# A change to a kernel

A Trainium2 kernel in raw Bass. Each change is traced through the code before it is run; then its result is given, and at the end why.

## The inputs

From the reference program:

~~~python
kernel_name = 'mk_hybrid_d1_jaxref_r4_a3fcd7'
~~~

The reference program's inputs, by name, type and shape:

~~~text
L0_attn_a_hidden_states: float32 [8, 512, 256]
L0_attn_a_Wq: float32 [256, 256]
L0_attn_a_bq: float32 [256]
L0_attn_a_Wk: float32 [256, 256]
L0_attn_a_bk: float32 [256]
L0_attn_a_Wv: float32 [256, 256]
L0_attn_a_bv: float32 [256]
L0_attn_a_Wo: float32 [256, 256]
L0_attn_a_bo: float32 [256]
L0_attn_b_conv_w: float32 [256, 1, 4]
L0_attn_b_conv_b: float32 [256]
L0_attn_b_x_proj_dt_w: float32 [64, 256]
L0_attn_b_dt_proj_w: float32 [256, 64]
L0_attn_b_dt_proj_b: float32 [256]
L0_attn_b_B_proj_w: float32 [16, 256]
L0_attn_b_C_proj_w: float32 [16, 256]
L0_attn_b_A_log: float32 [256, 16]
L0_attn_b_D_param: float32 [256]
L0_ffn_router_w: float32 [256, 8]
L0_ffn_w1: float32 [8, 256, 512]
L0_ffn_w3: float32 [8, 256, 512]
L0_ffn_w2: float32 [8, 512, 256]
~~~

## The kernel

This version passes the check below. Parts that the changes do not touch are left out, as marked.

~~~python
from contextlib import ExitStack
import concourse.bass as bass
from concourse import mybir
F32 = mybir.dt.float32
BF16 = mybir.dt.bfloat16
I32 = mybir.dt.int32
ALU = mybir.AluOpType
ACT = mybir.ActivationFunctionType
AX = mybir.AxisListType
P = 128
B, S, H = 8, 512, 256
NH, HD = 16, 16
T = B * S
NT = T // P
QT = S // P
HC = H // P
E, F = 8, 512
# ... lines 18 to 21 left out
KROWS = len(PAIRS) * HD
MROWS = KROWS + SPLITS
ROUTED = 2 * T
CAP = T + P
MTILES = ROUTED // P + E - 1
MTILES += MTILES % 2
# ... lines 28 to 34 stand in the diff
BIG = 3.0e38
LN_EXP = 'natural_log_exp_and_others'
MAGIC = 12582912.0
CF_ID, CF_TRI, CF_ONE = 0, P, 2 * P
CF_IOTA = 3 * P
CF_FRESH = CF_IOTA + QT * E
# ... lines 41 to 43 left out
CF_N = CF_TB + MTILES * E
CB_ID, CB_MT, CB_MR, CB_SEL = 0, 128, 256, 384
CB_N = CB_SEL + BCR * P
def rows(v, n):
    return v.rearrange("(a n) -> a n", a=1).to_broadcast([P, n])
def build_attention(nc, sems, x, cf, cb, d, eps, way):
    ident = cf[:, CF_ID:CF_ID + P]
    ident_b = cb[:, CB_ID:CB_ID + P]
    mask_t = cb[:, CB_MT:CB_MT + P]
    mask_r = cb[:, CB_MR:CB_MR + P]
# ... lines 54 to 56 left out
    with ExitStack() as ctx:
        def sb(name, shape, dt=F32):
            return ctx.enter_context(nc.sbuf_tensor(name, shape, dt))
        def ps(name, shape):
            return ctx.enter_context(nc.psum_tensor(name, shape, F32))
        used = []
        def sem(name):
            used.append(sems.enter_context(nc.semaphore(name)))
# ... lines 65 to 69 left out
        stats = sb("at_stats", [P, QT, 6])
# ... lines 71 to 73 left out
        pause = sb("at_pause", [P, 1])
# ... lines 75 to 133 left out
        way.begin(sems, ctx, [misc[1], misc[0]], misc[0], attnT)
        def schedule(eng, norm, project, values, maxima, attend):
            for b in range(2):
                norm(b)
                project(b, b)
                values(b, b)
                if b == 0:
                    maxima(0, 0)
            attend(0, 0, True, True)
            with eng.Fori(0, (B - 4) // 2) as it:
                for par in range(2):
                    attend(2 * it + 1 + par, 1 - par, True, True)
            attend(B - 3, 1, True, True)
            attend(B - 2, 0, True, False)
            attend(B - 1, 1, False, False)
# ... lines 149 to 157 left out
        block = ctx.enter_context(nc.Block())
        @block.sync
        def _(sp):
# ... lines 161 to 163 left out
            sp.dma_start(vbias[:, :], rows(d["bv"], H)).then_inc(w_in, 16)
            sp.dma_start(obias[:, :], rows(d["bo"], H)).then_inc(w_in, 16)
# ... lines 166 to 172 left out
            def stack(b, par):
                written, used = 16 * (b + 1), NH * (b - 1)
                sp.compute_val(used)
                sp.wait_ge(parts_out, written)
                if not isinstance(b, int) or b >= 2:
                    sp.wait_ge(pv_done, used)
# ... lines 179 to 223 left out
        def _(act):
            def norm(b):
                act.wait_ge(var_ready, b + 1)
                nc.scalar.activation(lnvar[:, :], mv[:, :, 1], ACT.Ln, bias=eps[:, 0:1]).then_inc(ln_done, 1)
# ... lines 228 to 296 left out
        def _(dve):
# ... lines 298 to 306 left out
            def normalize(b):
                dve.wait_ge(rstd_ready, b + 1)
                if not isinstance(b, int) or b >= 1:
                    dve.wait_ge(xT_psum, HC * b)
                for i in range(QT):
                    last = nc.vector.tensor_scalar(xh[:, i, :], x[:, QT * b + i, :], mv[:, i, 0:1], rstd[:, i:i + 1],
                                                   ALU.subtract, ALU.mult)
                last.then_inc(xh_ready, 1)
            def values(b, par):
                if not isinstance(b, int) or b >= 2:
                    dve.wait_ge(pv_done, NH * (b - 1))
                for n in range(2):
                    dve.wait_ge(v_psum, 2 * b + n + 1)
                    nc.vector.tensor_tensor(
# ... lines 321 to 323 left out
                        ALU.add).then_inc(v_evac, 1)
# ... lines 325 to 347 left out
            def group(b, g):
# ... lines 349 to 355 left out
                nc.vector.tensor_tensor(a, o[:, :, :, 0:HD],
                                        recip[:, g % 2].rearrange("p i (h a) -> p i h a", a=1).to_broadcast([P, QT, 4, HD]),
                                        ALU.mult).then_inc(o_read, 1)
            def attend(b, par, nxt, more):
# ... lines 360 to 381 left out
                for n in range(2):
# ... lines 383 to 385 left out
                    nc.vector.tensor_tensor(xb, xb, pair, ALU.add).then_inc(wo_evac, 1)
                    dve.wait_ge(wo_evac, 2 * b + n + 1)
                    nc.vector.tensor_tensor(
                        xb, xb, obias[:, :].rearrange("p (a e) -> p a e", a=1).to_broadcast([P, 2, H]),
                        ALU.add).then_inc(wo_sum, 1)
# ... lines 391 to 400 left out
            dve.wait_ge(wo_sum, 2 * B)
# ... lines 402 to 406 left out
        def _(pe):
# ... lines 408 to 503 left out
            def attend(b, par, nxt, more):
                pe.wait_ge(m_stacked, 16 * SPLITS * (b + 1))
                for h in range(NH):
# ... lines 507 to 524 left out
                    if not isinstance(b, int) or b >= 1:
# ... lines 526 to 532 left out
                        if h == 13:
                            pe.wait_ge(way.placed, b)
# ... lines 535 to 559 left out
            pe.wait_ge(way.router_in, 16)
            schedule(pe, norm, project, values, maxima, attend)
            pe.wait_ge(wo_evac, 2 * B)
# ... lines 563 to 566 left out
class Router:
    CHOOSE, PLACE = 12, 9
    def __init__(self, nc, keep_sems, keep, tag, x, cf, eps, zero, xs, scattered):
        def sb(name, shape, dt=F32):
            return keep.enter_context(nc.sbuf_tensor(f"{tag}_{name}", shape, dt))
        self.tag, self.zero, self.scattered = tag, zero, scattered
        self.router = sb("router", [P, HC, E])
        self.slots = [sb(f"slots{c}", [P, NT], I32) for c in range(2)]
        self.weights = [sb(f"weights{c}", [P, NT]) for c in range(2)]
# ... lines 576 to 580 left out
        self.router_in, self.step_end, self.pads_ready, self.gap_ready, self.ratio_ready = (
            keep_sems.enter_context(nc.semaphore(f"{tag}_{name}"))
            for name in ("router_in", "step_end", "pads_ready", "gap_ready", "ratio_ready"))
        self.nc, self.x, self.eps, self.xs = nc, x, eps, xs
        self.ident = cf[:, CF_ID:CF_ID + P]
        self.earlier = cf[:, CF_TRI:CF_TRI + P]
# ... lines 587 to 591 left out
        self.tiles = cf[:, CF_TB:CF_TB + MTILES * E].rearrange("p (t e) -> p t e", e=E)
    def begin(self, sems, ctx, turn_banks, logit_bank, xT=None):
        nc = self.nc
        def sb(name, shape, dt=F32):
            return ctx.enter_context(nc.sbuf_tensor(f"{self.tag}_{name}", shape, dt))
        def sem(name):
            self.used.append(sems.enter_context(nc.semaphore(f"{self.tag}_{name}")))
            return self.used[-1]
        self.used = []
        self.turn_banks, self.logit_bank = turn_banks, logit_bank
        self.stats_ = sb("stats", [P, QT, 6])
# ... lines 603 to 605 left out
        self.pause = sb("pause", [P, 1])
# ... lines 607 to 613 left out
        self.both = sb("both", [P, QT, E])
        self.total = sb("total", [P, E, QT])
        self.run = sb("run", [P, E, QT])
        self.place_ = sb("place", [P, QT, E])
# ... lines 618 to 628 left out
        self.step = sem("step")
        self.both_ready = sem("both_ready")
        self.counted = sem("counted")
        self.placed = sem("placed")
        self.slot_ready = sem("slot_ready")
        self.xh_free = sem("xh_free")
    def end(self, ctx):
        nc = self.nc
        def sb(name, shape, dt=F32):
            return ctx.enter_context(nc.sbuf_tensor(f"{self.tag}_{name}", shape, dt))
# ... lines 639 to 648 left out
    def start_dve(self, dve):
        nc = self.nc
        nc.vector.tensor_copy(self.free[:, :], self.region).then_inc(self.step_end, 1)
        dve.wait_ge(self.step_end, 1)
    def stats(self, dve, r):
        nc = self.nc
        for i in range(QT):
            last = nc.vector.bn_stats(self.stats_[:, i, :], self.x[:, QT * r + i, :])
        last.then_inc(self.stat_done, 1)
        dve.wait_ge(self.stat_done, r + 1)
        nc.vector.memset(self.pause[:, :], 0.0)
        for i in range(QT):
            last = nc.vector.bn_aggr(self.mv[:, i, :], self.stats_[:, i, :])
        last.then_inc(self.var_ready, 1)
    def normalize(self, dve, r, par):
        nc = self.nc
        dve.wait_ge(self.rstd_ready, r + 1)
        dve.wait_ge(self.xh_free, r + 1)
        for i in range(QT):
            last = nc.vector.tensor_scalar(self.xh[par][:, i, :], self.x[:, QT * r + i, :], self.mv[:, i, 0:1],
                                           self.rstd[:, i:i + 1], ALU.subtract, ALU.mult)
        last.then_inc(self.xh_ready, 1)
    def _then(self, dve, ins, r, k):
        ins.then_inc(self.step, 1)
        dve.wait_ge(self.step, (self.CHOOSE + self.PLACE) * r + k + 1)
    def choose(self, dve, r):
# ... lines 675 to 694 left out
        nc.vector.tensor_tensor(self.both[:, :, :], self.hot[0][:, :, :], self.hot[1][:, :, :], ALU.add).then_inc(self.both_ready, 1)
        nc.vector.tensor_tensor(self.gap[:, bass.ds(QT * r, QT)], self.top[1][:, :], self.top[0][:, :],
                                ALU.subtract).then_inc(self.gap_ready, 1)
    def place(self, dve, r, par):
# ... lines 699 to 715 left out
        ins.then_inc(self.placed, 1)
        dve.wait_ge(self.placed, r + 1)
# ... lines 718 to 724 left out
    def finish_dve(self, dve):
        nc = self.nc
        done = 1
        def then(ins):
# ... lines 729 to 731 left out
            dve.wait_ge(self.step_end, done)
# ... lines 733 to 752 left out
        then(nc.vector.scalar_tensor_tensor(out=self.delta[:, E - 1:E], in0=self.ends[:, E - 1:E], scalar=-float(ROUTED),
                                            in1=self.delta[:, E - 1:E], op0=ALU.add, op1=ALU.add))
# ... lines 755 to 762 left out
    def inv_std(self, act, r):
        nc = self.nc
        act.wait_ge(self.var_ready, r + 1)
        nc.scalar.activation(self.lnvar[:, :], self.mv[:, :, 1], ACT.Ln, bias=self.eps[:, 0:1]).then_inc(self.ln_done, 1)
        act.wait_ge(self.ln_done, r + 1)
        nc.scalar.activation(self.rstd[:, :], self.lnvar[:, :], ACT.Exp, scale=-0.5).then_inc(self.rstd_ready, 1)
    def turned_out(self, act, r):
        for c in range(HC):
            act.wait_ge(self.turned, HC * r + c + 1)
            self.nc.scalar.copy(self.xT[:, c, :], self.turn_banks[c][:, :]).then_inc(self.xT_ready, 1)
    def finish_act(self, act):
        act.wait_ge(self.gap_ready, B)
        self.nc.scalar.activation(self.gap[:, :], self.gap[:, :], ACT.Exp).then_inc(self.ratio_ready, 1)
    def turn(self, pe, r, par):
        pe.wait_ge(self.xh_ready, r + 1)
        for c in range(HC):
            for i in range(QT):
                last = self.nc.tensor.transpose(self.turn_banks[c][:, i * P:(i + 1) * P], self.xh[par][:, i, c * P:(c + 1) * P],
                                                self.ident)
            last.then_inc(self.turned, 1)
    def logits(self, pe, r):
        pe.wait_ge(self.xT_ready, HC * (r + 1))
        for i in range(QT):
            for c in range(HC):
                last = self.nc.tensor.matmul(self.logit_bank[:, i * E:(i + 1) * E], self.xT[:, c, i * P:(i + 1) * P],
                                             self.router[:, c, :], start=c == 0, stop=c == HC - 1)
        last.then_inc(self.routed, 1)
    def count(self, pe, r):
        pe.wait_ge(self.both_ready, r + 1)
        b = self.both[:, :, :].rearrange("p t e -> p (t e)")
        self.nc.tensor.matmul(self.logit_bank[:, 128:128 + QT * E], self.earlier, b, start=True, stop=True)
        self.nc.tensor.matmul(self.logit_bank[:, 256:256 + QT * E], self.ones, b, start=True, stop=True).then_inc(self.counted, 1)
    def _tick(self, n):
        return self.nc.gpsimd.tensor_tensor(self.tick[:, n:n + 1], self.part, self.part, ALU.mult)
    def start_pool(self, pool):
        for i in range(2):
            self._tick(1).then_inc(self.xh_free, 1)
            pool.wait_ge(self.xh_free, i + 1)
    def scatter(self, pool, r, par):
        pool.wait_ge(self.slot_ready, r + 1)
        self._tick(0)
        for c in range(2):
            for i in range(QT):
                pool.indirect_dma_start(out=self.xs, out_offset=bass.IndirectOffsetOnAxis(ap=self.slot_now[par][:, c, i:i + 1], axis=0),
                                        in_=self.xh[par][:, i, :], in_offset=None).then_inc(self.scattered, 16)
        pool.wait_ge(self.scattered, 16 * 2 * QT * (r + 1))
        self._tick(1).then_inc(self.xh_free, 1)
        pool.wait_ge(self.xh_free, r + 3)
    def finish_pool(self, pool):
        pool.wait_ge(self.pads_ready, 1)
        for e in range(E):
# ... lines 814 to 870 stand in the diff
    with ExitStack() as ctx:
        def sb(name, shape, dt=F32):
            return ctx.enter_context(nc.sbuf_tensor(f"{tag}_{name}", shape, dt))
        def ps(name, shape):
            return ctx.enter_context(nc.psum_tensor(f"{tag}_{name}", shape, F32))
        def sem(name):
            return sems.enter_context(nc.semaphore(f"{tag}_{name}"))
        xin = sb("xin", [P, LB, H])
# ... lines 879 to 882 left out
        yo = sb("yo", [P, LB, H])
        xT_p = ps("xT_p", [P, 512])
        gate_p = [ps(f"gate_p{i}", [P, F]) for i in range(2)]
        up_p = [ps(f"up_p{i}", [P, F]) for i in range(2)]
        hT_p = ps("hT_p", [P, FC, P])
        out_p = [ps(f"out_p{i}", [P, 512]) for i in range(2)]
# ... lines 889 to 903 left out
        block = ctx.enter_context(nc.Block())
        @block.sync
        def _(sp):
            for e in range(E):
                if e:
                    sp.wait_ge(w_in, 48 * e)
                for w, w_dram in zip(weights, weights_in):
                    sp.dma_start(w[:, e], w_dram[e].rearrange("(c p) f -> p c f", p=P)).then_inc(w_in, 16)
        @block.gpsimd
        def _(pool):
            for n in range(LB):
                pool.dma_start(xin[:, n, :], rows_of(pool, xs, n)).then_inc(loaded[n], 16)
            with pool.Fori(0, MTILES // LB - 1) as it:
                for n in range(LB):
                    pool.wait_ge(x_turned, LB * it + n + 1)
                    pool.dma_start(xin[:, n, :], rows_of(pool, xs, LB * it + n + LB)).then_inc(loaded[n], 16)
                    pool.wait_ge(y_ready, LB * it + n + 1)
                    pool.dma_start(ys_t[LB * it + n], yo[:, n, :]).then_inc(stored[n], 16)
            for n in range(LB):
                t = MTILES - LB + n
                pool.wait_ge(y_ready, t + 1)
                pool.dma_start(ys_t[t], yo[:, n, :]).then_inc(stored[n], 16)
            for n in range(LB):
                pool.wait_ge(stored[n], 16 * (MTILES // LB))
# ... lines 928 to 947 left out
        def _(dve):
            def put_out(it, t, par, n):
                dve.wait_ge(out_done, t + 1)
                nc.vector.tensor_copy(yo[:, n, :], out_p[par][:, 0:H]).then_inc(y_ready, 1)
            def gated(t, par):
                dve.wait_ge(up_done, t + 1)
                dve.wait_ge(silu_done, t + 1)
                nc.vector.tensor_tensor(hid[par][:, :], gate[par][:, :], up_p[par][:, :], ALU.mult).then_inc(hid_ready, 1)
# ... lines 956 to 959 left out
            def round_(it):
                for n in range(LB):
                    gated(LB * it + n, n % 2)
                    m = (n - 1) % LB
                    if n:
                        dve.wait_ge(stored[m], 16 * it)
                    elif not isinstance(it, int):
                        dve.wait_ge(stored[m], 16 * (it - 1))
# ... lines 968 to 971 left out
            dve.wait_ge(stored[LB - 1], 16 * (MTILES // LB - 1))
            put_out(0, MTILES - 1, (MTILES - 1) % 2, LB - 1)
        @block.tensor
        def _(pe):
# ... lines 976 to 1015 left out
            def round_(it):
                for n in range(LB):
                    t = LB * it + n
                    turn_h(t, n % 2)
                    gate_up(t + 1, (n + 1) % 2)
                    turn_x(t + 2, n % 2, (n + 2) % LB, it + (n + 2) // LB)
                    down(t, n % 2)
            round_(0)
            with pe.Fori(1, MTILES // LB - 1) as it:
                round_(it)
            for t in range(MTILES - LB, MTILES):
                turn_h(t, t % 2)
                if t + 1 < MTILES:
                    gate_up(t + 1, (t + 1) % 2)
# ... lines 1030 to 1071 stand in the diff
        def sb(name, shape, dt=F32):
            return ctx.enter_context(nc.sbuf_tensor(f"ma_{name}", shape, dt))
        def ps(name, shape):
            return ctx.enter_context(nc.psum_tensor(f"ma_{name}", shape, F32))
        def sem(name):
            return sems.enter_context(nc.semaphore(f"ma_{name}"))
# ... lines 1078 to 1080 left out
        wdt2 = sb("wdt2", [RANK, H])
# ... lines 1082 to 1086 left out
        stats = sb("stats", [P, QT, 6])
# ... lines 1088 to 1090 left out
        pause = sb("pause", [P, 1])
# ... lines 1092 to 1111 left out
        pp = [ps(f"pp{i}", [P, 512]) for i in range(2)]
# ... lines 1113 to 1132 left out
        z_read = sem("z_read")
# ... lines 1134 to 1141 left out
        dA_ready = sem("dA_ready")
        dBx_ready = sem("dBx_ready")
        scanned = sem("scanned")
        hC_ready = sem("hC_ready")
        summed = sem("summed")
        y_ready = sem("y_ready")
# ... lines 1148 to 1153 stand in the diff
                    norm[n](b, b)
                if b == 0:
                    for n in sorted(prepare):
                        prepare[n](0, 0)
            start()
            states(0, 0, True, True)
            with eng.Fori(0, (B - 4) // 2) as it:
                for par in range(2):
                    states(2 * it + 1 + par, 1 - par, True, True)
            states(B - 3, 1, True, True)
            states(B - 2, 0, True, False)
            states(B - 1, 1, False, False)
        def between(n, b, par, nxt, more, norm, prepare):
            if nxt and n in prepare:
                prepare[n](b + 1, 1 - par)
            if more and n in norm:
                norm[n](b + 2, par)
        block = ctx.enter_context(nc.Block())
        @block.sync
        def _(sp):
            by_half = "(c p) n -> p c n"
            sp.dma_start(convw[:, :, :], d["conv_w"].rearrange(by_half, p=P)).then_inc(w_in, 16)
            sp.dma_start(convb[:, :], d["conv_b"]).then_inc(w_in, 16)
            sp.dma_start(wdt[:, :, :], d["x_proj_dt_w"].rearrange(by_half, p=P)).then_inc(w_in, 16)
            sp.dma_start(wdt2[:, :], d["dt_proj_w"]).then_inc(w_in, 16)
            sp.dma_start(dtb[:, :], d["dt_proj_b"]).then_inc(w_in, 16)
            sp.dma_start(wbc[:, :, :], d["BC_proj_w"].rearrange(by_half, p=P)).then_inc(w_in, 16)
            sp.dma_start(A[:, :, :], d["A_log"].rearrange(by_half, p=P)).then_inc(w_in, 16)
            sp.dma_start(D[:, :], d["D_param"]).then_inc(w_in, 16)
        @block.gpsimd
        def _(pool):
            def soft(b, par):
# ... lines 1186 to 1193 left out
                nc.gpsimd.tensor_tensor(mag[:, :, :], mag[:, :, :], ez[:, :, :], ALU.add).then_inc(soft_step, 1)
                pool.wait_ge(soft_step, 3 * b + 3)
                nc.gpsimd.tensor_tensor(dt[par][:, :, :], mag[:, :, :], pos[:, :, :], ALU.add).then_inc(dt_ready, 1)
                pool.wait_ge(dt_ready, b + 1)
                nc.gpsimd.tensor_tensor(dtx[par][:, :, :], dt[par][:, :, :], xc[par][:, :, :], ALU.mult).then_inc(dtx_ready, 1)
            def split(b, par):
                pool.wait_ge(bc_copied, b + 1)
                nc.gpsimd.tensor_tensor(bc32[:, :], bc32[:, :], bcs[par][:, :], ALU.subtract).then_inc(bc_rest1, 1)
                pool.wait_ge(bc_part2, b + 1)
                r = slice(2 * BCR, 3 * BCR)
                nc.gpsimd.tensor_tensor(bcs[par][r], bc32[r], bcs[par][r], ALU.subtract).then_inc(bc_ready, 1)
                pool.wait_ge(bc_ready, b + 1)
            prepare = {0: split, 1: soft}
# ... lines 1207 to 1213 stand in the diff
            act.wait_ge(w_in, 16 * NW)
            nc.scalar.activation(A[:, :, :], A[:, :, :], ACT.Exp).then_inc(a_exp, 1)
            def inv_std(b, par):
                act.wait_ge(var_ready, b + 1)
                nc.scalar.activation(lnvar[:, :], mv[:, :, 1], ACT.Ln, bias=eps[:, 0:1]).then_inc(ln_done, 1)
                act.wait_ge(ln_done, b + 1)
                nc.scalar.activation(rstd[:, :], lnvar[:, :], ACT.Exp, scale=-0.5).then_inc(rstd_ready, 1)
            def turn(b, par):
                for c in range(HC):
                    act.wait_ge(turned, HC * b + c + 1)
                    nc.scalar.copy(xp[:, c, TAPS - 1:], pp[c][:, :]).then_inc(xp_ready, 1)
            def conv(b, par):
                if not isinstance(b, int) or b >= 2:
                    act.wait_ge(y_ready, b - 1)
                    act.wait_ge(dtx_ready, b - 1)
                for c in range(HC):
                    act.wait_ge(conv_done, HC * b + c + 1)
                    nc.scalar.activation(xc[par][:, c, :], pp[c][:, :], ACT.Silu, bias=convb[:, c:c + 1]).then_inc(xc_ready, 1)
                nc.scalar.preload_act_table_set(LN_EXP)
            def low_rank(b, par):
                act.wait_ge(low_done, b + 1)
                nc.scalar.copy(low[:, :], pp[0][0:RANK, :]).then_inc(low_ready, 1)
# ... lines 1236 to 1241 left out
                nc.scalar.copy(bc32[:, :], pp[1][0:SPLITS * BCR, :]).then_inc(bc_copied, 1)
# ... lines 1243 to 1246 left out
            def softplus(b, par):
                if not isinstance(b, int) or b >= 1:
                    act.wait_ge(dt_ready, b)
                for c in range(HC):
                    act.wait_ge(z_done, HC * b + c + 1)
                    nc.scalar.activation(mag[:, c, :], pp[c][:, :], ACT.Abs, bias=dtb[:, c:c + 1])
                    nc.scalar.activation(pos[:, c, :], pp[c][:, :], ACT.Relu, bias=dtb[:, c:c + 1]).then_inc(z_read, 1)
                act.wait_ge(z_read, HC * (b + 1))
# ... lines 1255 to 1259 left out
            norm = {14: inv_std}
            prepare = {4: turn, 7: conv, 9: low_rank, 10: second_part, 11: softplus}
            def states(b, par, nxt, more):
                act.wait_ge(dt_ready, b + 1)
                for n in range(NS):
                    g = NS * b + n
                    if n >= 2 or not isinstance(b, int) or b >= 1:
                        act.wait_ge(scanned, g - 1)
                    for c in range(HC):
# ... lines 1269 to 1276 stand in the diff
            for i in range(2):
                nc.vector.memset(dA[i][:, :, 0:1], 0.0)
            dve.wait_ge(w_in, 16 * NW)
            for c in range(HC):
                for k in range(TAPS):
                    nc.vector.tensor_scalar(taps[:, c, k, :], ident, convw[:, c, k:k + 1], None, ALU.mult)
# ... lines 1283 to 1288 stand in the diff
                dve.wait_ge(stat_done, b + 1)
                nc.vector.memset(pause[:, :], 0.0)
                for i in range(QT):
                    last = nc.vector.bn_aggr(mv[:, i, :], stats[:, i, :])
                last.then_inc(var_ready, 1)
            def normalize(b, par):
                dve.wait_ge(rstd_ready, b + 1)
                if not isinstance(b, int) or b >= 1:
                    dve.wait_ge(turned, HC * b)
                for i in range(QT):
                    last = nc.vector.tensor_scalar(xh[:, i, :], x[:, QT * b + i, :], mv[:, i, 0:1], rstd[:, i:i + 1],
                                                   ALU.subtract, ALU.mult)
                last.then_inc(xh_ready, 1)
            norm = {11: norm_stats, 15: normalize}
            def both(bank):
                return bank[:, :].rearrange("p (a t) -> p a t", a=1).to_broadcast([P, HC, S])
            def drive(b, par, n):
# ... lines 1306 to 1309 left out
                nc.vector.tensor_tensor(dBx[n % 2][:, :, :], dtx[par][:, :, :], both(bB[n % 2]), ALU.mult).then_inc(dBx_ready, 1)
            def scan(b, par, n):
# ... lines 1312 to 1315 left out
                nc.vector.tensor_tensor_scan(hs[n % 2][:, :, :].rearrange(flat), dA[n % 2][:, :, :].rearrange(flat),
                                             dBx[n % 2][:, :, :].rearrange(flat), 0.0, ALU.mult, ALU.add).then_inc(scanned, 1)
            def read(b, par, n):
# ... lines 1319 to 1321 left out
                if n >= 2 or not isinstance(b, int) or b >= 1:
                    dve.wait_ge(summed, g - 1)
                nc.vector.tensor_tensor(hC[n % 2][:, :, :], hs[n % 2][:, :, :], both(bC[n % 2]), ALU.mult).then_inc(hC_ready, 1)
            def start():
                drive(0, 0, 0)
                scan(0, 0, 0)
            def states(b, par, nxt, more):
                for n in range(NS):
                    if n:
                        drive(b, par, n)
# ... lines 1332 to 1337 stand in the diff
                if not isinstance(b, int) or b >= 1:
                    dve.wait_ge(y_turned, HC * b)
                for c in range(HC):
                    last = nc.vector.scalar_tensor_tensor(out=yT[:, c, :], in0=xc[par][:, c, :], scalar=D[:, c:c + 1],
                                                          in1=yp[:, c, :], op0=ALU.mult, op1=ALU.add)
                last.then_inc(y_ready, 1)
                if nxt:
                    scan(b + 1, 1 - par, 0)
                for c in range(HC):
# ... lines 1347 to 1353 stand in the diff
                pe.wait_ge(xh_ready, b + 1)
                if not isinstance(b, int) or b >= 2:
                    pe.wait_ge(y_added, HC * (b - 1))
                elif b == 1:
                    pe.wait_ge(z_read, HC)
                for c in range(HC):
                    for i in range(QT):
                        last = nc.tensor.transpose(pp[c][:, i * P:(i + 1) * P], xh[:, i, c * P:(c + 1) * P], ident)
                    last.then_inc(turned, 1)
            def conv(c):
                def step(b, par):
                    pe.wait_ge(xp_ready, HC * (b + 1))
                    for k in range(TAPS):
                        last = nc.tensor.matmul(pp[c][:, :], taps[:, c, k, :], xp[:, c, k:k + S], start=k == 0, stop=k == TAPS - 1)
                    last.then_inc(conv_done, 1)
                return step
# ... lines 1370 to 1377 left out
            def zed(b, par):
                pe.wait_ge(low_ready, b + 1)
                pe.wait_ge(bc_copied, b + 1)
                for c in range(HC):
                    nc.tensor.matmul(pp[c][:, :], wdt2[:, c * P:(c + 1) * P], low[:, :], start=True, stop=True).then_inc(z_done, 1)
            prepare = {1: turn, 4: conv(0), 5: conv(1), 7: low_rank, 9: zed}
            def spread(b, par, n):
# ... lines 1385 to 1391 left out
                if n >= 2 or not isinstance(b, int) or b >= 1:
                    pe.wait_ge(hC_ready, g - 1)
                sel = cb[0:SPLITS * BCR, CB_SEL + (NS + n) * P:CB_SEL + (NS + n + 1) * P]
                nc.tensor.matmul(bC[n % 2][:, :], sel, bcs[par][:, :], start=True, stop=True).then_inc(spread_C, 1)
            def add_up(b, par, n):
                g = NS * b + n
                pe.wait_ge(hC_ready, g + 1)
                if n == 0 and (not isinstance(b, int) or b >= 1):
# ... lines 1400 to 1402 left out
                last.then_inc(summed, 1)
            def states(b, par, nxt, more):
                for n in range(NS):
                    if n < NS - 1:
                        spread(b, par, n + 1)
                    elif nxt:
# ... lines 1409 to 1428 stand in the diff
        w1 = sb("w1", [P, E, HC, F])
        w3 = sb("w3", [P, E, HC, F])
        w2 = sb("w2", [P, E, FC, H])
        w_in = sems.enter_context(nc.semaphore(f"{tag}_w_in"))
        way.end(ctx)
        with nc.Block() as block:
            @block.vector
            def _(dve):
                way.finish_dve(dve)
            @block.scalar
            def _(act):
                nc.scalar.preload_act_table_set(LN_EXP)
                way.finish_act(act)
            @block.gpsimd
# ... lines 1443 to 1449 stand in the diff
    x_out = out.rearrange("b s h -> (b s) h").rearrange(token_major, p=P)
    xs = nc.dram_tensor("expert_rows_in", [ROWS, H], F32).ap()
    ys = nc.dram_tensor("expert_rows_out", [MTILES * P, H], F32).ap()
    with ExitStack() as sems, ExitStack() as ctx:
        x = ctx.enter_context(nc.sbuf_tensor("x", [P, NT, H], F32))
        cf = ctx.enter_context(nc.sbuf_tensor("cf", [P, CF_N], F32))
        cb = ctx.enter_context(nc.sbuf_tensor("cb", [P, CB_N], BF16))
        eps = ctx.enter_context(nc.sbuf_tensor("eps", [P, 1], F32))
        zero = ctx.enter_context(nc.sbuf_tensor("zero", [P, 1, H], F32))
        x_loaded = sems.enter_context(nc.semaphore("x_loaded"))
        zeroed = sems.enter_context(nc.semaphore("zeroed"))
        cleared = sems.enter_context(nc.semaphore("cleared"))
        pool_dmas = [(sems.enter_context(nc.semaphore(f"scattered_{tag}")),
                      [sems.enter_context(nc.semaphore(f"stored_{tag}_{i}")) for i in range(LB)],
                      [sems.enter_context(nc.semaphore(f"fetched_{tag}_{i}")) for i in range(RB)]) for tag in ("f1", "f2")]
        with nc.Block() as block:
            @block.sync
            def _(sp):
                sp.dma_start(x[:, :, :], x_in).then_inc(x_loaded, 16)
                sp.dma_start(cf[:, :], cf_in).then_inc(x_loaded, 16)
                sp.dma_start(cb[:, :], cb_in).then_inc(x_loaded, 16)
                sp.wait_ge(zeroed, 1)
                sp.dma_start(xs[E * CAP:ROWS].rearrange(token_major, p=P),
                             zero[:, :, :].to_broadcast([P, SPARE, H])).then_inc(cleared, 16)
                sp.wait_ge(x_loaded, 48)
            @block.vector
            def _(dve):
                nc.vector.memset(eps[:, :], EPS)
# ... lines 1478 to 1507 stand in the diff
    cf[:, CF_ID:CF_ID + P] = np.eye(P)
    cf[:, CF_TRI:CF_TRI + P] = i[:, None] < i[None, :]
    cf[:, CF_ONE:CF_ONE + P] = 1
    cf[:, CF_IOTA:CF_IOTA + QT * E] = np.tile(np.arange(E) - E, QT)
    cf[:, CF_FRESH:CF_FRESH + QT * E] = np.tile(np.arange(QT) > 0, E)
    cf[:, CF_REGION:CF_REGION + E] = np.arange(E) * CAP
    cf[:, CF_PART] = i
    cf[:, CF_TB:CF_TB + MTILES * E] = np.repeat(np.arange(MTILES) * P, E)
    cb = np.zeros((P, CB_N), bf16)
    cb[:, CB_ID:CB_ID + P] = np.eye(P)
    cb[:, CB_MT:CB_MT + P] = np.where(i[:, None] > i[None, :], MASKED, 0)
    cb[:, CB_MR:CB_MR + P] = np.where(i[None, :] > i[:, None], MASKED, 0)
    for r in range(BCR):
        for s in range(SPLITS):
            cb[s * BCR + r, CB_SEL + r * P:CB_SEL + (r + 1) * P] = 1
    return cf, cb
def kernel(**inputs):
# ... lines 1525 to 1532 left out
    at = {k: a["L0_attn_a_" + k] for k in ("Wq", "bq", "Wk", "bk", "Wv", "bv", "Wo", "bo")}
    ma = {k: a["L0_attn_b_" + k] for k in ("conv_w", "conv_b", "x_proj_dt_w", "dt_proj_w", "dt_proj_b",
                                           "B_proj_w", "C_proj_w", "A_log", "D_param")}
    cf, cb = _tables(_np, _ml.bfloat16)
    attention = {k: at[k].T for k in ("Wq", "Wk", "Wv", "Wo")}
    attention.update(bqk=_np.concatenate([at["bq"], at["bk"]]).reshape(2 * HC, P).T, bv=at["bv"], bo=at["bo"])
# ... lines 1539 to 1547 left out
    def dram(name, v):
        v = _np.ascontiguousarray(v)
        arrays[f"in_{name}_dram"] = v
        return nc.dram_tensor(f"in_{name}_dram", v.shape, _mybir.dt.from_np(v.dtype), kind="ExternalInput").ap()
    hidden_in = dram("hidden", a["L0_attn_a_hidden_states"])
    cf_in, cb_in = dram("cf", cf), dram("cb", cb)
    attention_in = {k: dram(k, v) for k, v in attention.items()}
    mamba_in = {k: dram(k, v) for k, v in mamba.items()}
    ffn_in = [dram(k, v) for k, v in ffn.items()]
# ... lines 1557 to 1560 left out
~~~

## The check

Each version is built for the chip and then run in the instruction-level simulator with its race detector on. The run must end, and the outputs must be finite and agree with the reference within bounds. A version can fail by a data race, a semaphore race, a deadlock, NaN or inf, wrong values, a read of memory that it has not written, or a refusal by the build. The simulator fills memory that was never written with NaN and refuses most reads of bytes that still belong to an earlier tile. The race detector takes semaphore waits and drains, with what follows from them, as order. Queue order serves between TensorE's matmuls and transposes, except in the row-tile case below; on another engine it does not order a compute instruction's write after an earlier compute instruction's read, whatever the distance. It also counts as data races, when nothing orders them, two engines on one PSUM bank and 32-partition quadrant, reads included; two matmuls from different row tiles of one tiling mode into one bank and quadrant; and two Pool instructions in which different Q7 cores both read or both write the same 16 partitions, the cores being counted from each operand's start partition. A wait on an engine's compute instruction covers its earlier compute instructions. Most reads of SBUF or PSUM bytes last written under another tensor's name are refused, padding included.

## Change 1, to the kernel above

~~~diff
--- before.py
+++ after.py
@@ -28,7 +28,7 @@
 SPARE = MTILES - ROUTED // P
 ROWS = E * CAP + SPARE * P
 LB = 4
-RB = 4
+RB = 8
 NS, RANK, TAPS = 16, 64, 4
 BCR = 2 * NS
 MASKED = -1e30
@@ -814,57 +814,6 @@
             pool.indirect_dma_start(out=self.xs, out_offset=bass.IndirectOffsetOnAxis(ap=self.pads[:, e:e + 1], axis=0),
                                     in_=self.zero[:, 0, :], in_offset=None).then_inc(self.scattered, 16)
         pool.wait_ge(self.scattered, 16 * (2 * NT + E))
-def build_route(nc, sems, way):
-    with ExitStack() as ctx:
-        def ps(name):
-            return ctx.enter_context(nc.psum_tensor(f"{way.tag}_{name}", [P, 512], F32))
-        way.begin(sems, ctx, [ps(f"turn{c}") for c in range(HC)], ps("logits"))
-        block = ctx.enter_context(nc.Block())
-        def pipeline(eng, first, step, last):
-            first(0, 0)
-            with eng.Fori(0, (B - 2) // 2) as it:
-                for par in range(2):
-                    step(2 * it + par, par)
-            step(B - 2, 0)
-            last(B - 1, 1)
-        @block.scalar
-        def _(act):
-            def first(r, par):
-                way.inv_std(act, r)
-                way.turned_out(act, r)
-            nc.scalar.preload_act_table_set(LN_EXP)
-            pipeline(act, first, lambda r, par: first(r + 1, 1 - par), lambda r, par: None)
-        @block.tensor
-        def _(pe):
-            pe.wait_ge(way.router_in, 16)
-            def first(r, par):
-                way.turn(pe, r, par)
-                way.logits(pe, r)
-            def step(r, par):
-                way.turn(pe, r + 1, 1 - par)
-                way.count(pe, r)
-                pe.wait_ge(way.placed, r + 1)
-                way.logits(pe, r + 1)
-            pipeline(pe, first, step, lambda r, par: way.count(pe, r))
-        @block.vector
-        def _(dve):
-            def first(r, par):
-                way.stats(dve, r)
-                way.normalize(dve, r, par)
-            def step(r, par):
-                way.stats(dve, r + 1)
-                way.choose(dve, r)
-                way.normalize(dve, r + 1, 1 - par)
-                way.place(dve, r, par)
-            def last(r, par):
-                way.choose(dve, r)
-                way.place(dve, r, par)
-            way.start_dve(dve)
-            pipeline(dve, first, step, last)
-        @block.gpsimd
-        def _(pool):
-            way.start_pool(pool)
-            pipeline(pool, lambda r, par: None, lambda r, par: way.scatter(pool, r, par), lambda r, par: way.scatter(pool, r, par))
 def build_experts(nc, sems, tag, cf, weights, weights_in, w_in, xs, ys, tile_expert, tile_row, stored):
     ident = cf[:, CF_ID:CF_ID + P]
     w1, w3, w2 = weights
@@ -1030,42 +979,50 @@
                 if t + 2 < MTILES:
                     turn_x(t + 2, t % 2, (t + 2) % LB, (t + 2) // LB)
                 down(t, t % 2)
-def build_combine(nc, sems, tag, x, ys, slots, weights, fetched, out=None):
+class Gather:
+    def __init__(self, nc, sems, ctx, tag, x, ys, way, fetched):
+        self.nc, self.x, self.ys, self.way, self.fetched = nc, x, ys, way, fetched
+        self.got = ctx.enter_context(nc.sbuf_tensor(f"{tag}_got", [P, RB, 2, H], F32))
+        self.first = sems.enter_context(nc.semaphore(f"{tag}_first"))
+        self.added = sems.enter_context(nc.semaphore(f"{tag}_added"))
+    def fetch(self, pool, tiles):
+        for t in tiles:
+            if t >= RB:
+                pool.wait_ge(self.added, t - RB + 1)
+            for c in range(2):
+                pool.indirect_dma_start(out=self.got[:, t % RB, c, :], out_offset=None, in_=self.ys,
+                                        in_offset=bass.IndirectOffsetOnAxis(ap=self.way.slots[c][:, t:t + 1], axis=0)
+                                        ).then_inc(self.fetched[t % RB], 16)
+    def add(self, dve, tiles):
+        for t in tiles:
+            dve.wait_ge(self.fetched[t % RB], 32 * (t // RB + 1))
+            self.nc.vector.scalar_tensor_tensor(out=self.x[:, t, :], in0=self.got[:, t % RB, 0, :],
+                                                scalar=self.way.weights[0][:, t:t + 1], in1=self.x[:, t, :],
+                                                op0=ALU.mult, op1=ALU.add).then_inc(self.first, 1)
+        for t in tiles:
+            dve.wait_ge(self.first, t + 1)
+            self.nc.vector.scalar_tensor_tensor(out=self.x[:, t, :], in0=self.got[:, t % RB, 1, :],
+                                                scalar=self.way.weights[1][:, t:t + 1], in1=self.x[:, t, :],
+                                                op0=ALU.mult, op1=ALU.add).then_inc(self.added, 1)
+def build_combine(nc, sems, tag, x, ys, way, fetched, out):
     with ExitStack() as ctx:
-        got = ctx.enter_context(nc.sbuf_tensor(f"{tag}_got", [P, RB, 2, H], F32))
-        first = sems.enter_context(nc.semaphore(f"{tag}_first"))
-        added = sems.enter_context(nc.semaphore(f"{tag}_added"))
+        gather = Gather(nc, sems, ctx, tag, x, ys, way, fetched)
         written = sems.enter_context(nc.semaphore(f"{tag}_written"))
         block = ctx.enter_context(nc.Block())
         @block.gpsimd
         def _(pool):
-            for t in range(NT):
-                if t >= RB:
-                    pool.wait_ge(added, t - RB + 1)
-                for c in range(2):
-                    pool.indirect_dma_start(out=got[:, t % RB, c, :], out_offset=None, in_=ys,
-                                            in_offset=bass.IndirectOffsetOnAxis(ap=slots[c][:, t:t + 1], axis=0)
-                                            ).then_inc(fetched[t % RB], 16)
+            gather.fetch(pool, range(NT))
         @block.vector
         def _(dve):
-            with dve.Fori(0, NT // RB) as it:
-                for n in range(RB):
-                    t = RB * it + n
-                    dve.wait_ge(fetched[n], 32 * (it + 1))
-                    nc.vector.scalar_tensor_tensor(out=x[:, t, :], in0=got[:, n, 0, :], scalar=weights[0][:, bass.ds(t, 1)],
-                                                   in1=x[:, t, :], op0=ALU.mult, op1=ALU.add).then_inc(first, 1)
-                    dve.wait_ge(first, t + 1)
-                    nc.vector.scalar_tensor_tensor(out=x[:, t, :], in0=got[:, n, 1, :], scalar=weights[1][:, bass.ds(t, 1)],
-                                                   in1=x[:, t, :], op0=ALU.mult, op1=ALU.add).then_inc(added, 1)
-        if out is not None:
-            @block.sync
-            def _(sp):
-                with sp.Fori(0, NT // RB) as it:
-                    first, done = RB * it, RB * it + RB
-                    sp.wait_ge(added, done)
-                    sp.dma_start(out[:, bass.ds(first, RB), :], x[:, bass.ds(first, RB), :]).then_inc(written, 16)
-                sp.wait_ge(written, 16 * (NT // RB))
-def build_mamba(nc, sems, x, cf, cb, d, eps):
+            for t in range(NT):
+                gather.add(dve, [t])
+        @block.sync
+        def _(sp):
+            for t in range(0, NT, 2):
+                sp.wait_ge(gather.added, t + 2)
+                sp.dma_start(out[:, t:t + 2, :], x[:, t:t + 2, :]).then_inc(written, 16)
+            sp.wait_ge(written, 16 * (NT // 2))
+def build_mamba(nc, sems, x, cf, cb, d, eps, ys, way1, fetched, way2):
     ident = cf[:, CF_ID:CF_ID + P]
     ones = cf[:, CF_ONE:CF_ONE + 1].rearrange("p (a t) -> p a t", a=1).to_broadcast([P, HC, S])
     with ExitStack() as ctx:
@@ -1148,6 +1105,8 @@
         y_turned = sem("y_turned")
         y_added = sem("y_added")
         NW = 8
+        gather = Gather(nc, sems, ctx, "f1", x, ys, way1, fetched)
+        way2.begin(sems, ctx, pp, pp[0])
         def schedule(eng, norm, prepare, start, states):
             for b in range(2):
                 for n in sorted(norm):
@@ -1207,7 +1166,12 @@
             def states(b, par, nxt, more):
                 for n in range(2):
                     between(n, b, par, nxt, more, {}, prepare)
-            schedule(pool, {}, prepare, lambda: None, states)
+                if not isinstance(b, int) or b >= 1:
+                    way2.scatter(pool, b - 1, 1 - par)
+            way2.start_pool(pool)
+            gather.fetch(pool, range(2 * QT))
+            schedule(pool, {}, prepare, lambda: gather.fetch(pool, range(2 * QT, NT)), states)
+            way2.scatter(pool, B - 1, (B - 1) % 2)
         @block.scalar
         def _(act):
             nc.scalar.preload_act_table_set(LN_EXP)
@@ -1269,8 +1233,15 @@
                         last = nc.scalar.activation(dA[n % 2][:, c, 1:], dt[par][:, c, 1:], ACT.Exp, scale=A[:, c, n:n + 1])
                     last.then_inc(dA_ready, 1)
                     between(n, b, par, nxt, more, norm, prepare)
+                    if not isinstance(b, int) or b >= 1:
+                        if n == 5:
+                            way2.inv_std(act, b - 1)
+                        if n == 13:
+                            way2.turned_out(act, b - 1)
             act.wait_ge(setup, 1)
             schedule(act, norm, prepare, lambda: None, states)
+            way2.inv_std(act, B - 1)
+            way2.turned_out(act, B - 1)
         @block.vector
         def _(dve):
             nc.vector.memset(xp[:, :, 0:TAPS - 1], 0.0)
@@ -1283,6 +1254,8 @@
             dve.wait_ge(a_exp, 1)
             nc.vector.tensor_scalar(A[:, :, :], A[:, :, :], -1.0, None, ALU.mult).then_inc(setup, 1)
             def norm_stats(b, par):
+                if isinstance(b, int) and b == 2:
+                    dve.wait_ge(gather.added, NT - 2)
                 for i in range(QT):
                     last = nc.vector.bn_stats(stats[:, i, :], x[:, QT * b + i, :])
                 last.then_inc(stat_done, 1)
@@ -1332,6 +1305,22 @@
                         scan(b, par, n)
                     read(b, par, n)
                     between(n, b, par, nxt, more, norm, {})
+                    if isinstance(b, int) and b == 0:
+                        if n < 12:
+                            gather.add(dve, range(2 * QT + 2 * n, 2 * QT + 2 * n + 2))
+                        else:
+                            dve.wait_ge(gather.added, NT)
+                    else:
+                        if n == 3:
+                            dve.wait_ge(y_added, HC * b)
+                            nc.vector.memset(pause[:, :], 0.0)
+                            way2.stats(dve, b - 1)
+                        if n == 6:
+                            way2.normalize(dve, b - 1, 1 - par)
+                        if n == 14:
+                            way2.choose(dve, b - 1)
+                        if n == 15:
+                            way2.place(dve, b - 1, 1 - par)
                 if nxt:
                     drive(b + 1, 1 - par, 0)
                 dve.wait_ge(summed, NS * (b + 1))
@@ -1347,7 +1336,15 @@
                     dve.wait_ge(y_turned, HC * b + c + 1)
                     xb = x[:, bass.ds(QT * b, QT), c * P:(c + 1) * P]
                     nc.vector.tensor_tensor(xb, xb, pp[c][:, :].rearrange("p (i e) -> p i e", i=QT), ALU.add).then_inc(y_added, 1)
+            way2.start_dve(dve)
+            gather.add(dve, range(2 * QT))
+            dve.wait_ge(gather.added, 2 * QT)
             schedule(dve, norm, {}, start, states)
+            dve.wait_ge(y_added, HC * B)
+            way2.stats(dve, B - 1)
+            way2.normalize(dve, B - 1, (B - 1) % 2)
+            way2.choose(dve, B - 1)
+            way2.place(dve, B - 1, (B - 1) % 2)
         @block.tensor
         def _(pe):
             def turn(b, par):
@@ -1409,20 +1406,35 @@
                         spread(b + 1, 1 - par, 0)
                     add_up(b, par, n)
                     between(n, b, par, nxt, more, {}, prepare)
+                    if not isinstance(b, int) or b >= 1:
+                        if n == 12:
+                            if nxt:
+                                pe.wait_ge(z_read, HC * (b + 2))
+                            else:
+                                pe.wait_ge(y_added, HC * b)
+                            way2.turn(pe, b - 1, 1 - par)
+                        if n == 13:
+                            way2.logits(pe, b - 1)
+                        if n == 14:
+                            way2.count(pe, b - 1)
                 pe.wait_ge(y_ready, b + 1)
-                if nxt:
+                if isinstance(b, int) and b == 0:
                     pe.wait_ge(z_read, HC * (b + 2))
                 else:
-                    pe.wait_ge(y_added, HC * b)
+                    pe.wait_ge(way2.placed, b)
                 for c in range(HC):
                     for i in range(QT):
                         last = nc.tensor.transpose(pp[c][:, i * P:(i + 1) * P], yT[:, c, i * P:(i + 1) * P], ident)
                     last.then_inc(y_turned, 1)
             pe.wait_ge(w_in, 16 * NW)
+            pe.wait_ge(way2.router_in, 16)
             pe.wait_ge(setup, 1)
             schedule(pe, {}, prepare, lambda: spread(0, 0, 0), states)
-def build_ffn(nc, sems, tag, x, cf, weights_in, xs, ys, way, pool_dmas, out=None):
-    _, stored, fetched = pool_dmas
+            pe.wait_ge(y_added, HC * B)
+            way2.turn(pe, B - 1, (B - 1) % 2)
+            way2.logits(pe, B - 1)
+            way2.count(pe, B - 1)
+def build_ffn(nc, sems, tag, cf, weights_in, xs, ys, way, stored):
     with ExitStack() as ctx:
         def sb(name, shape):
             return ctx.enter_context(nc.sbuf_tensor(f"{tag}_{name}", shape, F32))
@@ -1443,7 +1455,6 @@
             def _(pool):
                 way.finish_pool(pool)
         build_experts(nc, sems, tag, cf, (w1, w3, w2), weights_in[1:], w_in, xs, ys, way.tile_expert, way.tile_row, stored)
-        build_combine(nc, sems, tag, x, ys, way.slots, way.weights, fetched, out)
 def build_layers(nc, hidden, cf_in, cb_in, attention_in, mamba_in, ffn_in, out):
     token_major = "(t p) h -> p t h"
     x_in = hidden.rearrange("b s h -> (b s) h").rearrange(token_major, p=P)
@@ -1478,30 +1489,26 @@
                 nc.vector.memset(zero[:, :, :], 0.0).then_inc(zeroed, 1)
         def router(keep, tag, pool_dmas):
             return Router(nc, sems, keep, tag, x, cf, eps, zero, xs, pool_dmas[0])
-        with ExitStack() as keep:
-            way = router(keep, "f1", pool_dmas[0])
+        with ExitStack() as keep1, ExitStack() as keep2:
+            way1 = router(keep1, "f1", pool_dmas[0])
+            way2 = router(keep2, "f2", pool_dmas[1])
             with nc.Block() as block:
                 @block.sync
                 def _(sp):
-                    sp.dma_start(way.router[:, :, :], ffn_in[0].rearrange("(c p) e -> p c e", p=P)).then_inc(way.router_in, 16)
+                    for way in (way1, way2):
+                        sp.dma_start(way.router[:, :, :], ffn_in[0].rearrange("(c p) e -> p c e", p=P)).then_inc(way.router_in, 16)
                     sp.wait_ge(cleared, 16)
             with ExitStack() as attention_sems:
-                used = build_attention(nc, attention_sems, x, cf, cb, attention_in, eps, way)
+                used = build_attention(nc, attention_sems, x, cf, cb, attention_in, eps, way1)
                 with nc.Block() as block:
                     @block.gpsimd
                     def _(pool):
                         for s in used:
                             pool.sem_clear(s)
-            build_ffn(nc, sems, "f1", x, cf, ffn_in, xs, ys, way, pool_dmas[0])
-        build_mamba(nc, sems, x, cf, cb, mamba_in, eps)
-        with ExitStack() as keep:
-            way = router(keep, "f2", pool_dmas[1])
-            with nc.Block() as block:
-                @block.sync
-                def _(sp):
-                    sp.dma_start(way.router[:, :, :], ffn_in[0].rearrange("(c p) e -> p c e", p=P)).then_inc(way.router_in, 16)
-            build_route(nc, sems, way)
-            build_ffn(nc, sems, "f2", x, cf, ffn_in, xs, ys, way, pool_dmas[1], x_out)
+            build_ffn(nc, sems, "f1", cf, ffn_in, xs, ys, way1, pool_dmas[0][1])
+            build_mamba(nc, sems, x, cf, cb, mamba_in, eps, ys, way1, pool_dmas[0][2], way2)
+            build_ffn(nc, sems, "f2", cf, ffn_in, xs, ys, way2, pool_dmas[1][1])
+            build_combine(nc, sems, "f2", x, ys, way2, pool_dmas[1][2], x_out)
 def _tables(np, bf16):
     i = np.arange(P)
     cf = np.zeros((P, CF_N), np.float32)
~~~

### Trace

1. The diff in order.
- `RB` goes from 4 to 8: eight `fetched` semaphores per tag, and `got` is 8×2×256×4 = 16 KiB per partition.
- `build_route` goes, with its three PSUM banks and its waits.
- `Gather` holds `got`, `first`, `added`; `build_combine` uses it, with output in pairs of tiles.
- `build_mamba` takes a gather for f1 and a router `way2` on banks `pp[0]`, `pp[1]`, with `pp[0]` also the logit bank.
- Pool: `start_pool`, fetches, one scatter per batch. ACT: `inv_std` at n=5, `turned_out` at n=13. DVE: gather adds in batch 0, then stats at 3, normalize at 6, choose at 14, place at 15. PE: turn at 12, logits at 13, count at 14, and a new wait before the y transposes.
- `build_ffn` loses the combine. `build_layers` makes both routers at the start and loads both router weights.

2. Gather slots. Pool issues tiles 0..7 without a wait, 16 DMAs into eight slots. DVE waits `fetched[t % 8]` for 32, and both DMAs of a tile give 32. Tile 8 needs `added` 1, tile 16 needs 9, tile 31 needs 24. Its slot was last read by tile 23's second add, the 24th `added`. The next pair on a `fetched` semaphore starts only after DVE has used the previous pair, so no other increments can meet that wait.

3. Adds inside one call. With `range(8)` the first adds of all tiles come before the second ones, and each second add waits `first` ≥ t+1 before it reads x. The write after read of x[t] is covered by that same wait.

4. Does the gather deadlock with Pool's other work? Pool runs `split(0)`, `soft(0)`, then the fetches of 8..31. DVE's `start()` needs dtx of batch 0, which is before them. DVE adds two tiles per n in states(0): `added` is 8+2(n+1), so tile 31 is released after n=7. Pool then enters `split(1)`, which waits for ACT's `bc_copied` 2 at n=9. Nothing printed in DVE's n=0..7 needs that split, so the chain moves.

5. x read too early? Batches 0 and 1 are tiles 0..7, covered by `added` 8. `norm_stats(2)` runs in `between` at n=11, before that n's add; with the eight adds of tiles 0..7, n=0..10 bring the adds issued to 30, and the wait is `NT - 2` = 30. It can be met, and tiles 8..11 are long complete. From n=12 DVE waits for 32, which covers batches 3 to 7.

6. Parity and trips. The loop makes b=1..4, then 5, 6, 7. Batch b=1 has par 1, so r=0 uses `1 - par` = 0; b=7 has par 1 and r=6 uses 0. The tail uses r=7 with parity 1. Every round occurs once on all four engines.

7. Bank `pp` before turn, a middle trip b=3. Preparation of batch 4 uses both banks until softplus at ACT n=11. PE at n=12 waits `z_read` 2·5 = 10, which is batch 4's last Relu; earlier ACT reads are covered. For b=7 there is no preparation, and PE waits `y_added` 14, batch 6's residual reads. Both cases close there.

8. Bank `pp[0]` as both turn bank and logit bank. ACT copies both banks before `xT_ready` reaches HC(r+1), and `logits` waits for that count. The logit groups run one after another, so `start=` clearing the bank's bits does not cut an open sum. `count` waits `both_ready`, which follows the choice from the logits. Its columns 128 and 256 leave the logit data in place.

9. Bank `pp` after routing. The y transposes now wait `placed` ≥ b, that is place(b-1). The removed route pipeline guarded its logit bank with the same `placed` signal. The lines of `place` that read counts are left out. The old `z_read` wait for b ≥ 1 is subsumed by n=12 (b=0 keeps it). The next `turn` of a batch waits `y_added` for the residual reads.

10. Cross-engine order, b=1. DVE stats follow its n=3 scan; ACT's `inv_std` comes after dA5, and DVE's normalize at n=6 finds `rstd_ready`. PE's turn at n=12 follows its spread of 13, so DVE can do drive 13. ACT issues dA13 before `turned_out`. PE spreads 14 before `logits`, so DVE reaches choose at n=14; PE spreads 15 before `count`, so DVE reaches place. PE's y phase waits `placed`, issued before `y_ready`. No cycle appears.

11. Pool scatter. `scatter(b-1)` follows `soft(b+1)` and waits `slot_ready` from n=15. DVE's next needs, dtx and bc of batch b+1, are already issued. normalize(r) waits `xh_free` r+1, meaning scatter(r-2) is complete. For r=6 that is scatter(4), in states(5). The removed order waited for scatter(r-1) before place(r), but `slot_now[par]` has two copies, so r-2 is exactly enough.

12. Neighbours. The new memset of `pause` at n=3 follows a DVE memset, with an `rstd_ready` wait between. `way2.stats` waits `y_added` HC·b before reading x. `lnvar`, `rstd`, `xT` and `both` are rewritten only after `var_ready`, `turned` and `counted`. Pool ticks start at partition 0; `split`'s instruction on 64..95 has a wait on `bc_part2` before it and on `bc_ready` after.

13. DRAM. `xs` is rewritten by the f2 scatter after the f1 expert block has ended; `ys` is read in mamba and rewritten in f2's experts afterwards. The final combine waits `added` t+2 before storing tiles t and t+1.

14. Legality and space. PSUM gains no bank. SBUF gains `got` and the router's working tiles, while the expert weights are not live; the total cannot be formed from printed lines. Semaphores end up about seven more than before against the 256 on the core, of which some are reserved, also not summable. The activation sets hold: `conv` reloads `LN_EXP` after Silu.

15. No fault was found. The riskiest new access is the router's turn into `pp` between softplus and the y transposes; `z_read` HC(b+2) closes its front and `placed` b its back. Left over are unseen lines in `place` and resource totals. The forecast is a pass.

Verdict before the run: it passes the check (chance of passing: 82 in 100).

### Result

The version failed with a data race.

~~~text
RaceCondition: Serialization hazard (Pool instruction with Q7 core 4 reading SBUF partitions 64-79 then Pool instruction with Q7 core 0 reading SBUF partitions 64-79): the earlier instruction completes at semaphore $108 >= 128 and engine Pool has only waited for $108 >= 96 when the current instruction issues; two Q7 cores both reading, or both writing, the same 16 SBUF partitions at the same time can corrupt data and hang the Pool engine (seen on trn2 hardware). Make the Pool engine wait for the earlier instruction's completion before it issues the current one.
Earlier instruction:
I-9817 :  PL DMACopy out=[dt.float32@f1_got_set+256:[[4096, 128], [1, 256]]] in=[dt.float32@expert_rows_out_set:[[256, 9216], [1, 256]], dt.int32@f1_slots1_set+24:[[32, 128], [1, 1]], R[Pool_last_index_9815]] queue=qPoolDynamic mode=Copy oob_is_err=True cce_op=AluOpType.bypass single_packet=False ant_dge_precooked=False  update:S[fetched_f1_0]+=16
Current instruction:
I-9870 :  PL TensorTensor wait:S[ma_bc_part2]>=2 out=[dt.bfloat16@ma_bcs1_set+32768:[[512, 32], [1, 512]]] in=[dt.float32@ma_bc32_set+32768:[[512, 32], [1, 512]], dt.bfloat16@ma_bcs1_set+32768:[[512, 32], [1, 512]]] op=AluOpType.subtract  update:S[ma_bc_ready]++1
~~~

## Trying a fix

The indexed fetch I-9817 makes Q7 core 4 read slots1 on partitions 64-79. I-9870, in `split(1)`, starts at partition 64, so core 0 reads them there. Offset 24 is tile 24, whose second DMA brings `fetched_f1_0` to 4·32 = 128. Pool's last slot wait, `added` 24, proves only tiles up to 23, hence 96. `bc_part2` 2 carries DVE's scan of n=8 at the latest, issued before the add that waits for tile 24. The new `lambda: gather.fetch(pool, range(2 * QT, NT))` sets it off, and tiles 25 to 31 are equally open. Pool must see all eight `fetched` counts at 128 before `split(1)`. Waiting for `added` 32 there would likely deadlock, since ACT's second part at n=10 needs `bc_rest1`. Tiles 0..7 precede `split(0)` through `added` 8; `scatter` waits for its own DMAs.

~~~diff
--- before.py
+++ after.py
@@ -1171,5 +1171,9 @@
             way2.start_pool(pool)
             gather.fetch(pool, range(2 * QT))
-            schedule(pool, {}, prepare, lambda: gather.fetch(pool, range(2 * QT, NT)), states)
+            def fetch_rest():
+                gather.fetch(pool, range(2 * QT, NT))
+                for done in fetched:
+                    pool.wait_ge(done, 32 * (NT // RB))
+            schedule(pool, {}, prepare, fetch_rest, states)
             way2.scatter(pool, B - 1, (B - 1) % 2)
         @block.scalar
~~~

Each `fetched` semaphore receives four tiles of 32, so 128 is its final count and proves every gather complete before `split(1)`. Pool already needs DVE's adds up to n=7 to issue tile 31; the new waits need only the DMAs, so they add no cycle. No memory or semaphore is added. The remaining risk is a second fault in the router interleaving that this early stop hid, mainly in left-out lines of `place` or `choose`. Chance of passing: 83 in 100.

The patched version passed the check.

The run confirms that eight waits for 128 before `split(1)` pass; nothing was run on a chip. This cures the fault, and `split(0)` needed nothing more. It gives up the overlap of the last gathers with the start of `split(1)`; the counts are needed only before the subtract on `r`, and waits placed just there would keep more, though that version was not run. The deadlock with `added` 32 rests on left-out lines and was not run.

## Why change 1 failed

The rule is the check's: in two Pool instructions, different Q7 cores may not both read, or both write, the same 16 partitions unless waits or drains, with what follows from them, order the two. Before the change the fetches stood in `build_combine`'s Pool block with no Pool compute after them, and DVE waited for every one there.

On a chip the hazard is real on trn2: the message says it was seen on trn2 hardware, and the Trainium skill says consecutive Pool instructions are no barrier between cores. How often the overlap would occur is not known.

The trace in hindsight. Step 12 went wrong: "`split`'s instruction on 64..95 has a wait on `bc_part2` before it and on `bc_ready` after." It took the wait on `bc_part2`, whose increment is in lines not printed, as enough, without listing the gather DMAs still open. Step 4 had already put the fetches of 8..31 directly before `split(1)`, and step 2 had worked out `added` 24; the question to ask was what Pool, not DVE, knew of tiles 24 to 31.

The printed `scatter` shows the idiom: it waits for `scattered` before its last tick. `fetch` has no such wait, and the patched version supplies it after the second fetch. The first fetch is closed differently: `dve.wait_ge(gather.added, 2 * QT)` stands before the chain that feeds `split(0)`.

Step 14's "about seven more" semaphores agrees with the printed lines: `RB` adds four `fetched` semaphores for each of two tags, and the f1 combine's `written` goes.

To carry over. When indirect DMAs move into a block where Pool also computes, check that Pool has waited for each DMA's full count, itself or through another engine's signal, before a Pool instruction whose operand starts at another partition, so that a different core reads, or writes, 16 partitions that the earlier instruction also reads, or writes: the cores are counted from that start.
